# A change to a kernel

A Trainium2 kernel in raw Bass. Each change is traced through the code before it is run; then its result is given, and at the end why.

## The inputs

The reference program's inputs, by name, type and shape:

~~~text
x: float32 [32, 32, 128]
itok_B_0_63: int32 [32]
itok_B_0_2: int32 [32]
itok_B_0_7: int32 [32]
L0_cond_W: float32 [64, 128, 128]
L0_cond_b: float32 [64, 128]
L1_cond_W1: float32 [128, 32]
L1_cond_b1: float32 [32]
L1_cond_v: float32 [32]
L2_cond_weight: float32 [8, 128, 128]
L2_cond_bias: float32 [8, 128]
L3_cond_wi: float32 [512, 128]
L3_cond_wo: float32 [128, 512]
L3_cond_common_wi_a: float32 [16, 128]
L3_cond_common_wi_b: float32 [512, 16]
L3_cond_common_wo_a: float32 [16, 512]
L3_cond_common_wo_b: float32 [128, 16]
L3_cond_experts_wi_a: float32 [8, 16, 128]
L3_cond_experts_wi_b: float32 [8, 512, 16]
L3_cond_experts_wo_a: float32 [8, 16, 512]
L3_cond_experts_wo_b: float32 [8, 128, 16]
~~~

## The kernel

This version passes the check below. Parts that the changes do not touch are left out, as marked.

~~~python
from contextlib import ExitStack
import concourse.bass as bass
from concourse import mybir
F32 = mybir.dt.float32
F32R = mybir.dt.float32r
I32 = mybir.dt.int32
BF16 = mybir.dt.bfloat16
ALU = mybir.AluOpType
ACT = mybir.ActivationFunctionType
AX_X = mybir.AxisListType.X
P = 128
ALPHA = 2.0
NEG_INF = -1e30
CONSTS = (("ident", P), ("quad", P), ("dist", 32), ("own", 32), ("krow", 1), ("prow", 1))
def build_program(nc, x, ids, consts, W0, bias, w1, W2_t, wi_side, wo_side, common, out):
    B, S, D = x.shape
    NCAT = W0.shape[0]
    A = w1.shape[1] - 2
    E = W2_t.shape[1]
    R = common.shape[0]
    F = common.shape[1] // 2 - D
    Q = P // S
    NT = B // Q
    NG = NT // 2
    GB = 2 * Q
    HT = NT // 2
    HB = B // 2
    HN = HT * P
    NC = F // P
    assert D == P and S == 32 and A == 32 and E * R == P and HN == 512 and NT == 8 and NC == 4
    KB = NCAT + E
    CAT, TYPE, EXPERT = (slice(n * B, n * B + B) for n in range(3))
    PG = 3
    SG = GB - PG
    with ExitStack() as ctx:
        def sb(name, shape, dt=F32):
            return ctx.enter_context(nc.sbuf_tensor(name, shape, dt))
        def sem(name):
            return ctx.enter_context(nc.semaphore(name))
        bank = [ctx.enter_context(nc.psum_tensor(f"bank{i}", [P, 512], F32)) for i in range(8)]
        MIX0 = [bank[2], bank[3], bank[7], bank[5]]
        MIX = [bank[2], bank[3], bank[3], bank[2]]
        MIX2 = [bank[2], bank[3], bank[3], bank[2]]
        TURN1 = [bank[0], bank[1], bank[0], bank[1]]
        TURN = [bank[0], bank[1], bank[0], bank[1]]
        LOW2, OUT = bank[3], bank[4]
        RING = [bank[6], bank[7], bank[5]]
        consts_sb = sb("consts_sb", [P, sum(n for _, n in CONSTS)])
        cols, at = {}, 0
        for name, n in CONSTS:
            cols[name] = consts_sb[:, at:at + n]
            at += n
        ident = cols["ident"]
        quad = cols["quad"].rearrange("p (q s) -> p q s", q=Q)
        dist, own = cols["dist"], cols["own"]
        krow, prow = cols["krow"], cols["prow"]
        ids_sb = sb("ids_sb", [P, 3 * B], I32)
        ids_f = sb("ids_f", [P, 3 * B])
        oh_idf = sb("oh_idf", [KB, B])
        onehot = sb("onehot", [KB, NT, Q, S])
# ... lines 61 to 71 left out
        ex_mask = sb("ex_mask", [P, B])
        warm = sb("warm", [1, 1])
        busy = sb("busy", [P, 512], BF16)
        bias_rows = sb("bias_rows", [KB, 2 * D])
        w0_sb = sb("w0_sb", [P, B, D])
        w1_sb = sb("w1_sb", [P, A + 2])
        v_blocks = sb("v_blocks", [P, Q, S])
        w2_t = sb("w2_t", [P, E, D])
        w2_sel = sb("w2_sel", [P, B, D])
# ... lines 81 to 94 left out
        x1_t = sb("x1_t", [P, NT, P])
# ... lines 96 to 105 left out
        x2_t = sb("x2_t", [P, NT, P])
# ... lines 107 to 116 left out
        x_in = [sem(f"x_in{h}") for h in range(2)]
        w0_in = [sem(f"w0_in{g}") for g in range(NG)]
        w0_in_pool = [sem(f"w0_in_pool{g}") for g in range(NG)]
        ids_in, consts_in, w1_in, w2_in, bias_in, wi_in, wo_in, common_in = (sem(n) for n in (
            "ids_in", "consts_in", "w1_in", "w2_in", "bias_in", "wi_in", "wo_in", "common_in"))
        out_done = sem("out_done")
        w2_sel_pool = sem("w2_sel_pool")
        x0_turned, x1_turned, x2_turned, x3_turned = (sem(f"x{k}_turned") for k in range(4))
# ... lines 125 to 129 left out
        x0_t_ready, x1_t_ready, x2_t_ready, x3_hi_ready = (sem(n) for n in (
            "x0_t_ready", "x1_t_ready", "x2_t_ready", "x3_hi_ready"))
        warm_done, w2_sel_act, x0_t_ready_act, attn_ready, exp_ready = (sem(n) for n in (
            "warm_done", "w2_sel_act", "x0_t_ready_act", "attn_ready", "exp_ready"))
        hi_ready = {w: sem(w + "_hi_ready") for w in wide}
        low_hi_ready, hid_hi_ready, low2_hi_ready, mlp_copied = (sem(n) for n in (
            "low_hi_ready", "hid_hi_ready", "low2_hi_ready", "mlp_copied"))
# ... lines 137 to 139 left out
        mask_ready, cnt_step, cnt_ready, v_ready, wi_summed, wo_summed = (sem(n) for n in (
            "mask_ready", "cnt_step", "cnt_ready", "v_ready", "wi_summed", "wo_summed"))
# ... lines 142 to 144 left out
        probs_ready, den_ready, rden_ready, x2_ready, x3_ready, x3_lo_ready = (sem(n) for n in (
            "probs_ready", "den_ready", "rden_ready", "x2_ready", "x3_ready", "x3_lo_ready"))
        hid_used = sem("hid_used")
        low_m, low_lo_ready, hid_lo_ready, low2_m, low2_lo_ready, out_ready = (sem(n) for n in (
            "low_m", "low_lo_ready", "hid_lo_ready", "low2_m", "low2_lo_ready", "out_ready"))
        def tiles(g):
            return slice(2 * g, 2 * g + 2)
        def group_bank(b, w=P):
            return b[:, 0:2 * w].rearrange("p (t n) -> p t n", t=2)
        x_tok = x.rearrange("b s d -> (b s) d").rearrange("(t p) d -> p t d", p=P)
        out_tok = out.rearrange("b s d -> (b s) d").rearrange("(t p) d -> p t d", p=P)
        def gather_w0(eng, regs, b_first, landed):
            for k, reg in enumerate(regs):
                cat = eng.snap(reg, min_val=0, max_val=NCAT - 1)
                eng.dma_start(w0_sb[:, b_first + k, :], W0[bass.ds(cat, 1), :, :].rearrange("o d h -> (o d) h"))\
                   .then_inc(landed, 16)
        block = ctx.enter_context(nc.Block())
        @block.sync
        def _(sp):
            regs = [[sp.alloc_register(f"sp_cat{g}_{k}") for k in range(SG)] for g in range(2)]
            sp.load(regs[0], ids[0:1, 0:SG])
            gather_w0(sp, regs[0], 0, w0_in[0])
            sp.dma_start(w1_sb[:, :], w1).then_inc(w1_in, 16)
            for g in range(1, NG):
                sp.wait_ge(ids_in, 16)
                sp.load(regs[g % 2], ids_sb[0:1, GB * g:GB * g + SG])
                gather_w0(sp, regs[g % 2], GB * g, w0_in[g])
                if g == 1:
                    sp.dma_start(common_sb[:, :], common).then_inc(common_in, 16)
                    sp.dma_start(w2_t[:, :, :], W2_t).then_inc(w2_in, 16)
                    sp.dma_start(x0[:, HT:NT, :], x_tok[:, HT:NT, :]).then_inc(x_in[1], 16)
                    sp.dma_start(wi_side_sb[:, :], wi_side).then_inc(wi_in, 16)
            sp.dma_start(wo_side_sb[:, :], wo_side).then_inc(wo_in, 16)
            for h in range(2):
                for k in range(2):
                    g = 2 * h + k
                    sp.wait_ge(out_ready, g + 1)
                    sp.dma_start(out_tok[:, tiles(g), :], out_sb[:, tiles(g), :]).then_inc(out_done, 16)
            sp.wait_ge(out_done, 16 * NG)
        @block.gpsimd
        def _(pool):
            regs = [[pool.alloc_register(f"pool_cat{g}_{k}") for k in range(PG)] for g in range(2)]
            pool.load(regs[0], ids[0:1, SG:GB])
            gather_w0(pool, regs[0], SG, w0_in_pool[0])
            pool.wait_ge(ids_in, 16)
            for g in range(1, NG):
                pool.load(regs[g % 2], ids_sb[0:1, GB * g + SG:GB * g + GB])
                gather_w0(pool, regs[g % 2], GB * g + SG, w0_in_pool[g])
            ex_regs = [[pool.alloc_register(f"pool_ex{g}_{k}") for k in range(GB)] for g in range(2)]
            def select_w2(g):
                pool.load(ex_regs[g % 2], ids_sb[0:1, 2 * B + GB * g:2 * B + GB * g + GB])
                for k, reg in enumerate(ex_regs[g % 2], GB * g):
                    e = pool.snap(reg, min_val=0, max_val=E - 1)
                    pool.tensor_copy(w2_sel[:, k, :], w2_t[:, bass.ds(e, 1), :].rearrange("p o n -> p (o n)"))\
                        .then_inc(w2_sel_pool, 1)
            def weight_low(w):
                pool.wait_ge(hi_ready[w], 1)
                pool.tensor_tensor(split[w][1][:, :], wide[w], split[w][0][:, :].bitcast(F32), ALU.subtract)\
                    .then_inc(lo_ready[w], 1)
            pool.wait_ge(w2_in, 16)
            select_w2(1)
            weight_low("wi")
            weight_low("ewi_b")
            select_w2(2)
            weight_low("ewo_a")
            select_w2(3)
            weight_low("wo")
        @block.tensor
        def _(pe):
            def turn_x(src, g, b, done):
                for k in range(2):
                    mm = pe.transpose(b[:, k * P:k * P + P], src[:, 2 * g + k, 0:D], ident)
                mm.then_inc(done, 1)
            def keep_busy(n, b):
                for _ in range(n):
                    pe.matmul(b[:, :], busy[:, 0:P], busy[:, :], start=True, stop=True, skip_group_check=True)
            def turn_x0(h):
                pe.wait_ge(x_in[h], 16)
                for k in range(HT):
                    mm = pe.transpose(bank[5][:, k * P:k * P + P], x0[:, HT * h + k, :], ident)
                mm.then_inc(x0_turned, 1)
            def add_bias(g, b, k):
                for t in range(2):
                    pe.matmul(b[:, t * D:t * D + D], onehot[:, 2 * g + t, :, :].rearrange("k q s -> k (q s)"),
                              bias_rows[:, k * D:k * D + D], start=t == 0, stop=False, skip_group_check=True)
            def rows_times(src_t, w, b, g, done):
                for k in range(2):
                    for q in range(Q):
                        t = 2 * g + k
                        mm = pe.matmul(b[q * S:q * S + S, k * D:k * D + D], src_t[:, t, q * S:q * S + S],
                                       w[:, Q * t + q, :], start=False, stop=True, skip_group_check=True)
                mm.then_inc(done, 1)
            def layer0(g):
                pe.wait_ge(w0_in[g], 16 * SG)
                pe.wait_ge(w0_in_pool[g], 16 * PG)
                pe.wait_ge((x0_t_ready, x0_t_ready_act)[g // 2], 1)
                rows_times(x0_t, w0_sb, MIX0[g], g, l0_done)
            def turn_x1(g):
                pe.wait_ge(x1_ready, g + 1)
                turn_x(x1, g, TURN1[g], x1_turned)
            def attn_product(g):
                pe.wait_ge(x1_t_ready, g + 1)
                for q in range(Q):
                    mm = pe.matmul(MIX[g][q * S:q * S + S, 0:2 * S].rearrange("p (t l) -> p t l", t=2),
                                   w1_sb[:, 0:A], x1_t[:, tiles(g), q * S:q * S + S], start=True, stop=True)
                mm.then_inc(attn_in, 1)
            def score_product(g):
                pe.wait_ge(attn_ready, g + 1)
                pe.wait_ge(v_ready, 1)
                for q in range(Q):
                    mm = pe.matmul(MIX[g][q * S:q * S + S, 0:2 * S].rearrange("p (t l) -> p t l", t=2),
                                   v_blocks[:, q, :], attn[:, tiles(g), :], start=True, stop=True)
                mm.then_inc(scores_done, 1)
            def pool_rows(g):
                pe.wait_ge(probs_ready, g + 1)
                pe.wait_ge(ones_ready, 1)
                for k in range(2):
                    mm = pe.matmul(MIX[g][:, 256 * k:256 * k + D + 1],
                                   probs_b[:, 2 * g + k, :, :].rearrange("p q j -> p (q j)"),
                                   x1[:, 2 * g + k, 0:D + 1], start=True, stop=True)
                mm.then_inc(pooled, 1)
            def turn_x2(g):
                pe.wait_ge(x2_ready, 2 * (g + 1))
                turn_x(x2, g, TURN[g], x2_turned)
            def layer2(g):
                pe.wait_ge(x2_t_ready, g + 1)
                if g == 0:
                    pe.wait_ge(w2_sel_act, GB)
                else:
                    pe.wait_ge(w2_sel_pool, GB * g)
                rows_times(x2_t, w2_sel, MIX2[g], g, l2_done)
            def turn_x3(g):
                pe.wait_ge(x3_ready, g + 1)
                turn_x(x3, g, TURN[g], x3_turned)
            def three(acc, w, col, hi, lo, first, last):
                w_hi, w_lo = split[w]
                c = slice(col * P, col * P + P)
# ... lines 282 to 284 left out
            def ring(h, k):
                return RING[(5 * h + k) % 3][:, :]
            def half(a, h):
                return a[:, HN * h:HN * h + HN]
# ... lines 289 to 294 left out
            def low_rank(h):
                wait_ring(h, 0)
                pe.wait_ge(x3_hi_ready, 2 * (h + 1))
                pe.wait_ge(x3_lo_ready, 2 * (h + 1))
                three(ring(h, 0), "small", 0, half(x3_hi, h), half(x3_lo, h), True, True).then_inc(low_done, 1)
            def hidden_dense(h, c):
                wait_ring(h, c + 1)
                three(ring(h, c + 1), "wi", c, half(x3_hi, h), half(x3_lo, h), True, False)
            def hidden_low(h, c):
                if c == 0:
                    pe.wait_ge(low_hi_ready, h + 1)
                    pe.wait_ge(low_lo_ready, h + 1)
                three(ring(h, c + 1), "ewi_b", c, low_hi[0][h][:, :], low_lo[0][h][:, :], False, True)\
                    .then_inc(hid_done, 1)
            def out_low(h, c):
                pe.wait_ge(hid_hi_ready, 4 * h + c + 1)
                pe.wait_ge(hid_lo_ready, 4 * h + c + 1)
                if c == 0 and h == 1:
                    pe.wait_ge(low2_m, 1)
                mm = three(LOW2[:, :], "ewo_a", c, hid_hi[c][:, :], hid_lo[c][:, :], c == 0, c == NC - 1)
                if c == NC - 1:
                    mm.then_inc(low2_done, 1)
            def out_dense(h, c):
                if c == 0 and h == 1:
                    pe.wait_ge(mlp_copied, 2)
                mm = three(OUT[:, :], "wo", c, hid_hi[c][:, :], hid_lo[c][:, :], c == 0, False)
                mm.then_inc(hid_used, 1)
# ... lines 322 to 326 left out
            def turn_mlp(h):
                pe.wait_ge(x3_lo_ready, NG)
                for g in (2 * h, 2 * h + 1):
                    pe.wait_ge(mlp_copied, g + 1)
                    if h == 1:
                        pe.wait_ge(out_ready, g - 1)
                    for k in range(2):
                        t = 2 * (g % 2) + k
                        mm = pe.transpose(TURN[g][:, k * P:k * P + P], mlp_t[h][:, t * P:t * P + P], ident)
                    mm.then_inc(mlp_turned, 1)
# ... lines 337 to 340 left out
            def common_wo(c):
                mm = pe.matmul(bank[4][:, c * P:c * P + P], cwo_a[:, c * P:c * P + P], cwo_b, start=True, stop=True)
                if c == NC - 1:
                    mm.then_inc(wo_common, 1)
            pe.wait_ge(busy_ready, 1)
            keep_busy(8, bank[0])
            pe.wait_ge(consts_in, 16)
            turn_x0(0)
            pe.wait_ge(onehot_ready, 1)
            pe.wait_ge(bias_in, 16)
            add_bias(0, MIX0[0], 0)
            add_bias(1, MIX0[1], 0)
            keep_busy(3, bank[0])
            layer0(0)
            keep_busy(2, bank[1])
            turn_x1(0)
            keep_busy(1, bank[1])
            pe.wait_ge(w1_in, 16)
            attn_product(0)
            keep_busy(2, bank[1])
            layer0(1)
            score_product(0)
            keep_busy(1, bank[0])
# ... lines 364 to 373 left out
            pe.wait_ge(onehot_ready, 2)
            add_bias(2, MIX0[2], 0)
            turn_x0(1)
            for c in range(NC):
                common_wo(c)
            pool_rows(1)
            turn_x2(0)
            pe.wait_ge(x0_t_ready_act, 1)
            add_bias(3, MIX0[3], 0)
            pe.wait_ge(x2_ready, 2)
            add_bias(0, MIX2[0], 1)
            layer2(0)
            turn_x2(1)
            add_bias(1, MIX2[1], 1)
            turn_x3(0)
            layer2(1)
            layer0(2)
            turn_x3(1)
            layer0(3)
            pe.wait_ge(x3_lo_ready, 1)
            turn_x1(2)
            pe.wait_ge(hi_ready["small"], 1)
            pe.wait_ge(lo_ready["small"], 1)
            low_rank(0)
            pe.wait_ge(x3_ready, 2)
            attn_product(2)
            pe.wait_ge(hi_ready["wi"], 1)
            pe.wait_ge(lo_ready["wi"], 1)
            hidden_dense(0, 0)
            score_product(2)
            pe.wait_ge(x1_ready, 4)
            hidden_dense(0, 1)
            pe.wait_ge(x3_lo_ready, 2)
            turn_x1(3)
            hidden_dense(0, 2)
            attn_product(3)
            pe.wait_ge(hi_ready["ewi_b"], 1)
            pe.wait_ge(lo_ready["ewi_b"], 1)
            hidden_low(0, 0)
            pool_rows(2)
            hidden_low(0, 1)
            score_product(3)
            hidden_low(0, 2)
            turn_x2(2)
            hidden_dense(0, 3)
            add_bias(2, MIX2[2], 1)
            layer2(2)
            hidden_low(0, 3)
            turn_x3(2)
            pe.wait_ge(x3_ready, 3)
            pe.wait_ge(hi_ready["ewo_a"], 1)
            pe.wait_ge(lo_ready["ewo_a"], 1)
            out_low(0, 0)
            pool_rows(3)
            out_low(0, 1)
            out_low(0, 2)
            out_low(0, 3)
            turn_x2(3)
            add_bias(3, MIX2[3], 1)
            pe.wait_ge(hi_ready["wo"], 1)
            pe.wait_ge(lo_ready["wo"], 1)
            out_dense(0, 0)
            layer2(3)
            out_dense(0, 1)
            turn_x3(3)
            out_dense(0, 2)
            out_dense(0, 3)
            low_rank(1)
# ... lines 442 to 457 left out
            turn_mlp(1)
        @block.scalar
        def _(act):
            regs = [act.alloc_register(f"act_ex{k}") for k in range(GB)]
            def copy_turned(dst, b, g, col, turned, ready):
                act.wait_ge(turned, g + 1)
                act.copy(dst[:, tiles(g), :].rearrange("p t n -> p (t n)"), b[:, col:col + 2 * P]).then_inc(ready, 1)
            def select_w2(g):
                for k in range(GB):
                    e = act.snap(regs[GB * g + k], min_val=0, max_val=E - 1)
                    act.copy(w2_sel[:, GB * g + k, :], w2_t[:, bass.ds(e, 1), :].rearrange("p o n -> p (o n)"))\
                       .then_inc(w2_sel_act, 1)
            def copy_x0():
                act.wait_ge(x0_turned, 2)
                act.copy(x0_t[:, HT:NT, :].rearrange("p t n -> p (t n)"), bank[5][:, :]).then_inc(x0_t_ready_act, 1)
            def attn_tanh(g):
                act.wait_ge(attn_in, g + 1)
                act.activation(attn[:, tiles(g), :].rearrange("p t l -> p (t l)"), MIX[g][:, 0:2 * S], ACT.Tanh,
                               bias=w1_sb[:, A:A + 1]).then_inc(attn_ready, 1)
            def exp_scores(g):
                act.wait_ge(below_t_ready, g + 1)
                act.activation(probs_t[:, tiles(g), :].rearrange("p t l -> p (t l)"),
                               below_t[:, tiles(g), :].rearrange("p t l -> p (t l)"), ACT.Exp).then_inc(exp_ready, 1)
            def x3_high(g):
                act.wait_ge(x3_turned, g + 1)
                act.copy(x3_hi[:, 2 * P * g:2 * P * (g + 1)], TURN[g][:, 0:2 * P]).then_inc(x3_hi_ready, 1)
            def weight_high(w):
                act.copy(split[w][0][:, :], wide[w]).then_inc(hi_ready[w], 1)
            def low_high(k, h, m, ready, parts=1):
                for i in range(parts):
                    act.wait_ge(m, h + 1 + i)
                    c = slice(i * HN // parts, (i + 1) * HN // parts)
                    act.copy(low_hi[k][h][:, c], low[k][h][:, c]).then_inc(ready, 1)
            def hidden_high(h, c):
                act.wait_ge(hid_done, 4 * h + c + 1)
                if h == 1:
                    act.wait_ge(hid_used, c + 1)
                act.activation(hid_hi[c][:, :], RING[(5 * h + c + 1) % 3][:, :], ACT.Relu).then_inc(hid_hi_ready, 1)
            def copy_mlp(h):
                act.wait_ge(mlp_done, h + 1)
                for k in range(2):
                    c = slice(2 * P * k, 2 * P * (k + 1))
                    act.copy(mlp_t[h][:, c], OUT[:, c]).then_inc(mlp_copied, 1)
            act.dma_start(ids_sb[:, :], ids.partition_broadcast(P)).then_inc(ids_in, 16)
            act.dma_start(consts_sb[:, :], consts).then_inc(consts_in, 16)
            act.dma_start(x0[:, 0:HT, :], x_tok[:, 0:HT, :]).then_inc(x_in[0], 16)
            act.dma_start(bias_rows[:, :], bias).then_inc(bias_in, 16)
            act.wait_ge(ones_ready, 1)
            act.activation(warm[:, :], x1[0:1, 0, D:D + 1], ACT.Exp).then_inc(warm_done, 1)
            act.wait_ge(ids_in, 16)
            act.load(regs, ids_sb[0:1, 2 * B:2 * B + GB])
            copy_turned(x1_t, TURN1[0], 0, 0, x1_turned, x1_t_ready)
            attn_tanh(0)
            copy_turned(x1_t, TURN1[1], 1, 0, x1_turned, x1_t_ready)
            exp_scores(0)
            attn_tanh(1)
            act.wait_ge(w2_in, 16)
            select_w2(0)
            exp_scores(1)
            copy_x0()
            copy_turned(x2_t, TURN[0], 0, 0, x2_turned, x2_t_ready)
            act.wait_ge(wi_in, 16)
            weight_high("small")
            copy_turned(x2_t, TURN[1], 1, 0, x2_turned, x2_t_ready)
            act.wait_ge(wi_summed, 1)
            weight_high("wi")
            x3_high(0)
            weight_high("ewi_b")
            x3_high(1)
            copy_turned(x1_t, TURN1[2], 2, 0, x1_turned, x1_t_ready)
            act.wait_ge(wo_in, 16)
            weight_high("ewo_a")
            attn_tanh(2)
            low_high(0, 0, low_m, low_hi_ready)
            copy_turned(x1_t, TURN1[3], 3, 0, x1_turned, x1_t_ready)
            exp_scores(2)
            act.wait_ge(wo_summed, 1)
            weight_high("wo")
            attn_tanh(3)
            hidden_high(0, 0)
            hidden_high(0, 1)
            copy_turned(x2_t, TURN[2], 2, 0, x2_turned, x2_t_ready)
            exp_scores(3)
            hidden_high(0, 2)
            x3_high(2)
            hidden_high(0, 3)
            copy_turned(x2_t, TURN[3], 3, 0, x2_turned, x2_t_ready)
            x3_high(3)
            low_high(1, 0, low2_m, low2_hi_ready)
            low_high(0, 1, low_m, low_hi_ready)
# ... lines 548 to 553 left out
        def _(dve):
            def copy_x0():
                dve.wait_ge(x0_turned, 1)
                dve.tensor_copy(x0_t[:, 0:HT, :].rearrange("p t n -> p (t n)"), bank[5][:, :]).then_inc(x0_t_ready, 1)
            def make_x1(g):
                dve.wait_ge(l0_done, g + 1)
                dve.wait_ge(x_in[g // 2], 16)
                dve.tensor_tensor(x1[:, tiles(g), 0:D], group_bank(MIX0[g]), x0[:, tiles(g), :], ALU.add)\
                   .then_inc(x1_ready, 1)
            def below_top(g):
                t = tiles(g)
                dve.wait_ge(scores_done, g + 1)
                dve.scalar_tensor_tensor(out=scores[:, t, :], in0=hidden[:, t, :], scalar=NEG_INF,
                                         in1=group_bank(MIX[g], S), op0=ALU.mult, op1=ALU.add).then_inc(masked, 1)
                dve.wait_ge(masked, g + 1)
                dve.tensor_reduce(top[:, t], scores[:, t, :], AX_X, ALU.max).then_inc(top_ready, 1)
                dve.wait_ge(top_ready, g + 1)
                dve.tensor_tensor(below[:, t, :], scores[:, t, :], top[:, t].unsqueeze(2).to_broadcast([P, 2, S]),
                                  ALU.subtract).then_inc(below_ready, 1)
                dve.wait_ge(below_ready, g + 1)
                dve.transpose(below_t[:, t, :].rearrange("p t l -> p (t l)"),
                              below[:, t, :].rearrange("p t l -> p (t l)")).then_inc(below_t_ready, 1)
            def block_probs(g):
                dve.wait_ge(exp_ready, g + 1)
                for k in range(2):
                    ins = dve.tensor_tensor(probs_b[:, 2 * g + k, :, :],
                                            probs_t[:, 2 * g + k, :].unsqueeze(1).to_broadcast([P, Q, S]),
                                            quad[:, :, :], ALU.mult)
                ins.then_inc(probs_ready, 1)
            def make_den(g):
                t = tiles(g)
                dve.wait_ge(pooled, g + 1)
                dve.tensor_tensor(den[:, t], MIX[g][:, :].rearrange("p (t n) -> p t n", t=2)[:, :, D],
                                  cnt[:, t], ALU.mult).then_inc(den_ready, 1)
                dve.wait_ge(den_ready, g + 1)
                dve.reciprocal(rden[:, t], den[:, t]).then_inc(rden_ready, 1)
            def make_x2(g):
                dve.wait_ge(rden_ready, g + 1)
                for k in range(2):
                    dve.scalar_tensor_tensor(out=x2[:, 2 * g + k, :], in0=MIX[g][:, 256 * k:256 * k + D],
                                             scalar=rden[:, 2 * g + k:2 * g + k + 1], in1=x1[:, 2 * g + k, 0:D],
                                             op0=ALU.mult, op1=ALU.add).then_inc(x2_ready, 1)
            def make_x3(g):
                dve.wait_ge(l2_done, g + 1)
                dve.tensor_tensor(x3[:, tiles(g), :], group_bank(MIX2[g]), x2[:, tiles(g), :], ALU.add)\
                   .then_inc(x3_ready, 1)
            def x3_low(g):
                c = slice(2 * P * g, 2 * P * (g + 1))
                dve.wait_ge(x3_hi_ready, g + 1)
                dve.tensor_tensor(x3_lo[:, c], TURN[g][:, 0:2 * P], x3_hi[:, c].bitcast(F32), ALU.subtract)\
                   .then_inc(x3_lo_ready, 1)
            def add_common(w_sum, w_t, b, done, ready):
                dve.wait_ge(done, 1)
                dve.scalar_tensor_tensor(out=w_sum[:, :], in0=b[:, :], scalar=ALPHA, in1=w_t[:, 0:F],
                                         op0=ALU.mult, op1=ALU.add).then_inc(ready, 1)
# ... lines 609 to 612 left out
            def mask_low(k, h, b, done, m, parts=1):
                dve.wait_ge(done, h + 1)
                n = HB // parts
                for i in range(parts):
                    c = slice(i * n * S, (i + 1) * n * S)
                    dve.tensor_tensor(low[k][h][:, c].rearrange("p (b s) -> p b s", s=S),
                                      b[:, c].rearrange("p (b s) -> p b s", s=S),
                                      ex_mask[:, HB * h + i * n:HB * h + i * n + n].unsqueeze(2).to_broadcast([P, n, S]),
                                      ALU.mult).then_inc(m, 1)
            def low_low(k, h, hi_ready, ready, parts=1):
                for i in range(parts):
                    dve.wait_ge(hi_ready, h + 1 + i)
                    c = slice(i * HN // parts, (i + 1) * HN // parts)
                    dve.tensor_tensor(low_lo[k][h][:, c], low[k][h][:, c], low_hi[k][h][:, c].bitcast(F32),
                                      ALU.subtract).then_inc(ready, 1)
            def hidden_lo(h, c):
                dve.wait_ge(hid_hi_ready, 4 * h + c + 1)
                dve.scalar_tensor_tensor(out=hid_lo[c][:, :], in0=RING[(5 * h + c + 1) % 3][:, :], scalar=0.0,
                                         in1=hid_hi[c][:, :].bitcast(F32), op0=ALU.max, op1=ALU.subtract)\
                   .then_inc(hid_lo_ready, 1)
# ... lines 633 to 638 left out
            dve.memset(x1[:, :, D:D + 2], 1.0).then_inc(ones_ready, 1)
            dve.wait_ge(ids_in, 16)
            dve.tensor_copy(oh_idf[0:NCAT, :], ids_sb[0:NCAT, CAT]).then_inc(idf_ready, 1)
            dve.tensor_copy(oh_idf[NCAT:KB, :], ids_sb[NCAT:KB, EXPERT]).then_inc(idf_ready, 1)
            dve.tensor_copy(ids_f[:, :], ids_sb[:, :]).then_inc(idf_ready, 1)
            dve.wait_ge(consts_in, 16)
            dve.wait_ge(idf_ready, 2)
            for h in range(2):
                dve.tensor_scalar(onehot[:, HT * h:HT * h + HT, :, :].rearrange("p t q s -> p (t q) s"),
                                  oh_idf[:, HB * h:HB * h + HB].unsqueeze(2).to_broadcast([KB, HB, S]),
                                  krow[0:KB, :], None, ALU.is_equal).then_inc(onehot_ready, 1)
            dve.wait_ge(idf_ready, 3)
            dve.tensor_tensor(ty_own[:, :, :], ids_f[:, TYPE].rearrange("p (t q) -> p t q", q=Q),
                              quad[:, :, 0].unsqueeze(1).to_broadcast([P, NT, Q]), ALU.mult).then_inc(ty_step, 1)
            copy_x0()
            dve.wait_ge(ty_step, 1)
            dve.tensor_reduce(ty[:, :], ty_own[:, :, :], AX_X, ALU.add).then_inc(ty_step, 1)
            dve.wait_ge(ty_step, 2)
            for n, op in enumerate((ALU.is_equal, ALU.is_equal, ALU.is_ge)):
                dve.tensor_scalar(is_ty[:, n, :], ty[:, :], float(n), None, op).then_inc(ty_step, 1)
            dve.wait_ge(ty_step, 5)
            dve.tensor_tensor(hide_sign[:, :], is_ty[:, 0, :], is_ty[:, 1, :], ALU.subtract).then_inc(mask_step, 1)
            dve.wait_ge(mask_step, 1)
            dve.tensor_tensor(hide_side[:, :, :], hide_sign[:, :].unsqueeze(2).to_broadcast([P, NT, S]),
                              dist.unsqueeze(1).to_broadcast([P, NT, S]), ALU.mult).then_inc(mask_step, 1)
            dve.tensor_tensor(hide_own[:, :, :], is_ty[:, 2, :].unsqueeze(2).to_broadcast([P, NT, S]),
                              own.unsqueeze(1).to_broadcast([P, NT, S]), ALU.mult).then_inc(mask_step, 1)
            dve.wait_ge(mask_step, 3)
            dve.scalar_tensor_tensor(out=hidden[:, :, :], in0=hide_side[:, :, :], scalar=0.0, in1=hide_own[:, :, :],
                                     op0=ALU.is_gt, op1=ALU.add).then_inc(mask_ready, 1)
            make_x1(0)
            dve.wait_ge(w1_in, 16)
            dve.tensor_scalar(v_blocks[:, :, :], quad, w1_sb[:, A + 1:A + 2], None, ALU.mult).then_inc(v_ready, 1)
            dve.wait_ge(mask_ready, 1)
            dve.tensor_reduce(n_hidden[:, :], hidden[:, :, :], AX_X, ALU.add).then_inc(cnt_step, 1)
            dve.wait_ge(cnt_step, 1)
            dve.tensor_scalar(cnt[:, :], n_hidden[:, :], -1.0, float(S), ALU.mult, ALU.add).then_inc(cnt_ready, 1)
            make_x1(1)
            below_top(0)
# ... lines 678 to 698 left out
            dve.scalar_tensor_tensor(out=ex_mask[:, :], in0=ex_off[:, :], scalar=float(1 - R), in1=ex_le[:, :],
                                     op0=ALU.is_ge, op1=ALU.mult).then_inc(ex_ready, 1)
            dve.wait_ge(ex_ready, 1)
            mask_low(0, 0, RING[0], low_done, low_m)
            below_top(2)
            low_low(0, 0, low_hi_ready, low_lo_ready)
            block_probs(2)
            dve.wait_ge(wo_in, 16)
            add_common(wo_sum, wo_side_sb, bank[4], wo_common, wo_summed)
            make_den(2)
            make_x2(2)
            hidden_lo(0, 0)
            below_top(3)
            hidden_lo(0, 1)
            block_probs(3)
            make_x3(2)
            hidden_lo(0, 2)
            x3_low(2)
            hidden_lo(0, 3)
            make_den(3)
            make_x2(3)
            make_x3(3)
            mask_low(1, 0, LOW2, low2_done, low2_m)
            x3_low(3)
            low_low(1, 0, low2_hi_ready, low2_lo_ready)
# ... lines 724 to 732 left out
def kernel(x, itok_B_0_63, itok_B_0_2, itok_B_0_7, L0_cond_W, L0_cond_b, L1_cond_W1, L1_cond_b1, L1_cond_v,
# ... lines 734 to 740 left out
    S = x.shape[1]
    ncat, D = L0_cond_b.shape
    E = L2_cond_bias.shape[0]
    F = L3_cond_wi.shape[0]
    p = _np.arange(P)[:, None]
    l = _np.arange(S)[None, :]
    j = p % S
    parts = {"ident": _np.eye(P), "quad": p // S == _np.arange(P)[None, :] // S, "dist": l - j, "own": l == j,
             "krow": _np.where(p < ncat, p, p - ncat), "prow": p}
    consts = _np.concatenate([parts[name] for name, _ in CONSTS], axis=1).astype(_np.float32)
    bias = _np.zeros((ncat + E, 2 * D), L0_cond_b.dtype)
    bias[:ncat, :D] = L0_cond_b
    bias[ncat:, D:] = L2_cond_bias
    def by_chunk(w):
        return _np.asarray(w).reshape(F // P, P, -1).transpose(1, 0, 2).reshape(P, -1)
    def expert_t(w):
        return _np.asarray(w).transpose(0, 2, 1).reshape(P, -1)
    spread = lambda w: _np.tile(_np.asarray(w), P // S)[:, None]
    arrays = {
        "x": x,
        "ids": _np.concatenate([itok_B_0_63, itok_B_0_2, itok_B_0_7])[None, :],
        "consts": consts,
        "W0": L0_cond_W,
        "bias": bias,
        "w1": _np.concatenate([L1_cond_W1, spread(L1_cond_b1), spread(L1_cond_v)], axis=1),
        "W2_t": _np.asarray(L2_cond_weight).transpose(2, 0, 1),
        "wi_side": _np.concatenate([_np.asarray(L3_cond_wi).T, expert_t(L3_cond_experts_wi_b),
                                    _np.asarray(L3_cond_experts_wi_a).reshape(P, D).T,
# ... lines 769 to 776 left out
    dram = {name: nc.dram_tensor(name + "_dram", a.shape, _mybir.dt.from_np(a.dtype), kind="ExternalInput").ap()
            for name, a in arrays.items()}
    out = nc.dram_tensor("out_dram", tuple(x.shape), _mybir.dt.from_np(_np.dtype("float32")), kind="ExternalOutput").ap()
    build_program(nc, out=out, **dram)
# ... lines 781 to 783 left out
~~~

## The check

Each version is built for the chip and then run in the instruction-level simulator with its race detector on. The run must end, and the outputs must be finite and agree with the reference within bounds. A version can fail by a data race, a semaphore race, a deadlock, NaN or inf, wrong values, a read of memory that it has not written, or a refusal by the build. The simulator fills memory that was never written with NaN and refuses most reads of bytes that still belong to an earlier tile. The race detector takes semaphore waits and drains, with what follows from them, as order. Queue order serves between TensorE's matmuls and transposes, except in the row-tile case below; on another engine it does not order a compute instruction's write after an earlier compute instruction's read, whatever the distance. It also counts as data races, when nothing orders them, two engines on one PSUM bank and 32-partition quadrant, reads included; two matmuls from different row tiles of one tiling mode into one bank and quadrant; and two Pool instructions in which different Q7 cores both read or both write the same 16 partitions, the cores being counted from each operand's start partition. A wait on an engine's compute instruction covers its earlier compute instructions. Most reads of SBUF or PSUM bytes last written under another tensor's name are refused, padding included.

## Change 1, to the kernel above

~~~diff
--- before.py
+++ after.py
@@ -11,11 +11,12 @@
 P = 128
 ALPHA = 2.0
 NEG_INF = -1e30
-CONSTS = (("ident", P), ("quad", P), ("dist", 32), ("own", 32), ("krow", 1), ("prow", 1))
-def build_program(nc, x, ids, consts, W0, bias, w1, W2_t, wi_side, wo_side, common, out):
+FIRST = (("ident", P), ("quad", P), ("dist", 32), ("own", 32), ("krow", 1), ("prow", 1),
+         ("bias", 2 * P), ("w1", 32), ("b1", 1), ("v", 1))
+def build_program(nc, x, ids, first, W0, W2_t, wi_side, wo_side, common, out):
     B, S, D = x.shape
     NCAT = W0.shape[0]
-    A = w1.shape[1] - 2
+    A = dict(FIRST)["w1"]
     E = W2_t.shape[1]
     R = common.shape[0]
     F = common.shape[1] // 2 - D
@@ -32,6 +33,7 @@
     CAT, TYPE, EXPERT = (slice(n * B, n * B + B) for n in range(3))
     PG = 3
     SG = GB - PG
+    AW = GB + 2
     with ExitStack() as ctx:
         def sb(name, shape, dt=F32):
             return ctx.enter_context(nc.sbuf_tensor(name, shape, dt))
@@ -40,20 +42,21 @@
         bank = [ctx.enter_context(nc.psum_tensor(f"bank{i}", [P, 512], F32)) for i in range(8)]
         MIX0 = [bank[2], bank[3], bank[7], bank[5]]
         MIX = [bank[2], bank[3], bank[3], bank[2]]
-        MIX2 = [bank[2], bank[3], bank[3], bank[2]]
+        MIX2 = [bank[2], bank[3], bank[4], bank[2]]
         TURN1 = [bank[0], bank[1], bank[0], bank[1]]
         TURN = [bank[0], bank[1], bank[0], bank[1]]
         LOW2, OUT = bank[3], bank[4]
         RING = [bank[6], bank[7], bank[5]]
-        consts_sb = sb("consts_sb", [P, sum(n for _, n in CONSTS)])
+        first_sb = sb("first_sb", [P, sum(n for _, n in FIRST)])
         cols, at = {}, 0
-        for name, n in CONSTS:
-            cols[name] = consts_sb[:, at:at + n]
+        for name, n in FIRST:
+            cols[name] = first_sb[:, at:at + n]
             at += n
         ident = cols["ident"]
         quad = cols["quad"].rearrange("p (q s) -> p q s", q=Q)
         dist, own = cols["dist"], cols["own"]
         krow, prow = cols["krow"], cols["prow"]
+        bias_rows = cols["bias"][0:KB, :]
         ids_sb = sb("ids_sb", [P, 3 * B], I32)
         ids_f = sb("ids_f", [P, 3 * B])
         oh_idf = sb("oh_idf", [KB, B])
@@ -72,9 +75,7 @@
         ex_mask = sb("ex_mask", [P, B])
         warm = sb("warm", [1, 1])
         busy = sb("busy", [P, 512], BF16)
-        bias_rows = sb("bias_rows", [KB, 2 * D])
         w0_sb = sb("w0_sb", [P, B, D])
-        w1_sb = sb("w1_sb", [P, A + 2])
         v_blocks = sb("v_blocks", [P, Q, S])
         w2_t = sb("w2_t", [P, E, D])
         w2_sel = sb("w2_sel", [P, B, D])
@@ -117,8 +118,8 @@
         x_in = [sem(f"x_in{h}") for h in range(2)]
         w0_in = [sem(f"w0_in{g}") for g in range(NG)]
         w0_in_pool = [sem(f"w0_in_pool{g}") for g in range(NG)]
-        ids_in, consts_in, w1_in, w2_in, bias_in, wi_in, wo_in, common_in = (sem(n) for n in (
-            "ids_in", "consts_in", "w1_in", "w2_in", "bias_in", "wi_in", "wo_in", "common_in"))
+        ids_in, first_in, w2_in, wi_in, wo_in, common_in = (sem(n) for n in (
+            "ids_in", "first_in", "w2_in", "wi_in", "wo_in", "common_in"))
         out_done = sem("out_done")
         w2_sel_pool = sem("w2_sel_pool")
         x0_turned, x1_turned, x2_turned, x3_turned = (sem(f"x{k}_turned") for k in range(4))
@@ -164,7 +165,6 @@
             regs = [[sp.alloc_register(f"sp_cat{g}_{k}") for k in range(SG)] for g in range(2)]
             sp.load(regs[0], ids[0:1, 0:SG])
             gather_w0(sp, regs[0], 0, w0_in[0])
-            sp.dma_start(w1_sb[:, :], w1).then_inc(w1_in, 16)
             for g in range(1, NG):
                 sp.wait_ge(ids_in, 16)
                 sp.load(regs[g % 2], ids_sb[0:1, GB * g:GB * g + SG])
@@ -190,10 +190,12 @@
             for g in range(1, NG):
                 pool.load(regs[g % 2], ids_sb[0:1, GB * g + SG:GB * g + GB])
                 gather_w0(pool, regs[g % 2], GB * g + SG, w0_in_pool[g])
-            ex_regs = [[pool.alloc_register(f"pool_ex{g}_{k}") for k in range(GB)] for g in range(2)]
+            ex_regs = [[pool.alloc_register(f"pool_ex{g}_{k}") for k in range(n)] for g, n in enumerate((GB, 2 * GB - AW))]
             def select_w2(g):
-                pool.load(ex_regs[g % 2], ids_sb[0:1, 2 * B + GB * g:2 * B + GB * g + GB])
-                for k, reg in enumerate(ex_regs[g % 2], GB * g):
+                regs = ex_regs[g == 1]
+                first = AW if g == 1 else GB * g
+                pool.load(regs, ids_sb[0:1, 2 * B + first:2 * B + GB * g + GB])
+                for k, reg in enumerate(regs, first):
                     e = pool.snap(reg, min_val=0, max_val=E - 1)
                     pool.tensor_copy(w2_sel[:, k, :], w2_t[:, bass.ds(e, 1), :].rearrange("p o n -> p (o n)"))\
                         .then_inc(w2_sel_pool, 1)
@@ -246,7 +248,7 @@
                 pe.wait_ge(x1_t_ready, g + 1)
                 for q in range(Q):
                     mm = pe.matmul(MIX[g][q * S:q * S + S, 0:2 * S].rearrange("p (t l) -> p t l", t=2),
-                                   w1_sb[:, 0:A], x1_t[:, tiles(g), q * S:q * S + S], start=True, stop=True)
+                                   cols["w1"], x1_t[:, tiles(g), q * S:q * S + S], start=True, stop=True)
                 mm.then_inc(attn_in, 1)
             def score_product(g):
                 pe.wait_ge(attn_ready, g + 1)
@@ -268,10 +270,9 @@
                 turn_x(x2, g, TURN[g], x2_turned)
             def layer2(g):
                 pe.wait_ge(x2_t_ready, g + 1)
-                if g == 0:
-                    pe.wait_ge(w2_sel_act, GB)
-                else:
-                    pe.wait_ge(w2_sel_pool, GB * g)
+                pe.wait_ge(w2_sel_act, AW if g else GB)
+                if g:
+                    pe.wait_ge(w2_sel_pool, GB * (g + 1) - AW)
                 rows_times(x2_t, w2_sel, MIX2[g], g, l2_done)
             def turn_x3(g):
                 pe.wait_ge(x3_ready, g + 1)
@@ -344,20 +345,16 @@
                     mm.then_inc(wo_common, 1)
             pe.wait_ge(busy_ready, 1)
             keep_busy(8, bank[0])
-            pe.wait_ge(consts_in, 16)
+            pe.wait_ge(first_in, 16)
             turn_x0(0)
             pe.wait_ge(onehot_ready, 1)
-            pe.wait_ge(bias_in, 16)
             add_bias(0, MIX0[0], 0)
+            layer0(0)
             add_bias(1, MIX0[1], 0)
-            keep_busy(3, bank[0])
-            layer0(0)
-            keep_busy(2, bank[1])
             turn_x1(0)
             keep_busy(1, bank[1])
-            pe.wait_ge(w1_in, 16)
             attn_product(0)
-            keep_busy(2, bank[1])
+            keep_busy(1, bank[1])
             layer0(1)
             score_product(0)
             keep_busy(1, bank[0])
@@ -374,35 +371,34 @@
             pe.wait_ge(onehot_ready, 2)
             add_bias(2, MIX0[2], 0)
             turn_x0(1)
-            for c in range(NC):
-                common_wo(c)
+            common_wo(0)
             pool_rows(1)
             turn_x2(0)
-            pe.wait_ge(x0_t_ready_act, 1)
-            add_bias(3, MIX0[3], 0)
             pe.wait_ge(x2_ready, 2)
             add_bias(0, MIX2[0], 1)
             layer2(0)
             turn_x2(1)
             add_bias(1, MIX2[1], 1)
+            common_wo(1)
             turn_x3(0)
             layer2(1)
             layer0(2)
             turn_x3(1)
+            pe.wait_ge(x0_t_ready_act, 1)
+            add_bias(3, MIX0[3], 0)
             layer0(3)
-            pe.wait_ge(x3_lo_ready, 1)
-            turn_x1(2)
             pe.wait_ge(hi_ready["small"], 1)
             pe.wait_ge(lo_ready["small"], 1)
             low_rank(0)
-            pe.wait_ge(x3_ready, 2)
-            attn_product(2)
+            turn_x1(2)
             pe.wait_ge(hi_ready["wi"], 1)
             pe.wait_ge(lo_ready["wi"], 1)
             hidden_dense(0, 0)
-            score_product(2)
+            pe.wait_ge(x3_ready, 2)
+            attn_product(2)
             pe.wait_ge(x1_ready, 4)
             hidden_dense(0, 1)
+            score_product(2)
             pe.wait_ge(x3_lo_ready, 2)
             turn_x1(3)
             hidden_dense(0, 2)
@@ -410,32 +406,34 @@
             pe.wait_ge(hi_ready["ewi_b"], 1)
             pe.wait_ge(lo_ready["ewi_b"], 1)
             hidden_low(0, 0)
+            score_product(3)
+            hidden_low(0, 1)
             pool_rows(2)
-            hidden_low(0, 1)
-            score_product(3)
+            common_wo(2)
+            common_wo(3)
             hidden_low(0, 2)
+            hidden_dense(0, 3)
             turn_x2(2)
-            hidden_dense(0, 3)
+            pe.wait_ge(wo_summed, 1)
             add_bias(2, MIX2[2], 1)
+            hidden_low(0, 3)
             layer2(2)
-            hidden_low(0, 3)
-            turn_x3(2)
-            pe.wait_ge(x3_ready, 3)
             pe.wait_ge(hi_ready["ewo_a"], 1)
             pe.wait_ge(lo_ready["ewo_a"], 1)
             out_low(0, 0)
             pool_rows(3)
+            turn_x3(2)
             out_low(0, 1)
             out_low(0, 2)
-            out_low(0, 3)
             turn_x2(3)
             add_bias(3, MIX2[3], 1)
+            out_low(0, 3)
+            layer2(3)
             pe.wait_ge(hi_ready["wo"], 1)
             pe.wait_ge(lo_ready["wo"], 1)
             out_dense(0, 0)
-            layer2(3)
+            turn_x3(3)
             out_dense(0, 1)
-            turn_x3(3)
             out_dense(0, 2)
             out_dense(0, 3)
             low_rank(1)
@@ -458,14 +456,14 @@
             turn_mlp(1)
         @block.scalar
         def _(act):
-            regs = [act.alloc_register(f"act_ex{k}") for k in range(GB)]
-            def copy_turned(dst, b, g, col, turned, ready):
+            regs = [act.alloc_register(f"act_ex{k}") for k in range(AW)]
+            def copy_turned(dst, b, g, turned, ready):
                 act.wait_ge(turned, g + 1)
-                act.copy(dst[:, tiles(g), :].rearrange("p t n -> p (t n)"), b[:, col:col + 2 * P]).then_inc(ready, 1)
-            def select_w2(g):
-                for k in range(GB):
-                    e = act.snap(regs[GB * g + k], min_val=0, max_val=E - 1)
-                    act.copy(w2_sel[:, GB * g + k, :], w2_t[:, bass.ds(e, 1), :].rearrange("p o n -> p (o n)"))\
+                act.copy(dst[:, tiles(g), :].rearrange("p t n -> p (t n)"), b[:, 0:2 * P]).then_inc(ready, 1)
+            def select_w2(first, last):
+                for k in range(first, last):
+                    e = act.snap(regs[k], min_val=0, max_val=E - 1)
+                    act.copy(w2_sel[:, k, :], w2_t[:, bass.ds(e, 1), :].rearrange("p o n -> p (o n)"))\
                        .then_inc(w2_sel_act, 1)
             def copy_x0():
                 act.wait_ge(x0_turned, 2)
@@ -473,7 +471,7 @@
             def attn_tanh(g):
                 act.wait_ge(attn_in, g + 1)
                 act.activation(attn[:, tiles(g), :].rearrange("p t l -> p (t l)"), MIX[g][:, 0:2 * S], ACT.Tanh,
-                               bias=w1_sb[:, A:A + 1]).then_inc(attn_ready, 1)
+                               bias=cols["b1"]).then_inc(attn_ready, 1)
             def exp_scores(g):
                 act.wait_ge(below_t_ready, g + 1)
                 act.activation(probs_t[:, tiles(g), :].rearrange("p t l -> p (t l)"),
@@ -499,49 +497,49 @@
                     c = slice(2 * P * k, 2 * P * (k + 1))
                     act.copy(mlp_t[h][:, c], OUT[:, c]).then_inc(mlp_copied, 1)
             act.dma_start(ids_sb[:, :], ids.partition_broadcast(P)).then_inc(ids_in, 16)
-            act.dma_start(consts_sb[:, :], consts).then_inc(consts_in, 16)
+            act.dma_start(first_sb[:, :], first).then_inc(first_in, 16)
             act.dma_start(x0[:, 0:HT, :], x_tok[:, 0:HT, :]).then_inc(x_in[0], 16)
-            act.dma_start(bias_rows[:, :], bias).then_inc(bias_in, 16)
             act.wait_ge(ones_ready, 1)
             act.activation(warm[:, :], x1[0:1, 0, D:D + 1], ACT.Exp).then_inc(warm_done, 1)
             act.wait_ge(ids_in, 16)
-            act.load(regs, ids_sb[0:1, 2 * B:2 * B + GB])
-            copy_turned(x1_t, TURN1[0], 0, 0, x1_turned, x1_t_ready)
+            act.load(regs, ids_sb[0:1, 2 * B:2 * B + AW])
+            copy_turned(x1_t, TURN1[0], 0, x1_turned, x1_t_ready)
             attn_tanh(0)
-            copy_turned(x1_t, TURN1[1], 1, 0, x1_turned, x1_t_ready)
+            copy_turned(x1_t, TURN1[1], 1, x1_turned, x1_t_ready)
             exp_scores(0)
             attn_tanh(1)
             act.wait_ge(w2_in, 16)
-            select_w2(0)
+            select_w2(0, GB)
             exp_scores(1)
+            select_w2(GB, AW)
             copy_x0()
-            copy_turned(x2_t, TURN[0], 0, 0, x2_turned, x2_t_ready)
+            copy_turned(x2_t, TURN[0], 0, x2_turned, x2_t_ready)
             act.wait_ge(wi_in, 16)
             weight_high("small")
-            copy_turned(x2_t, TURN[1], 1, 0, x2_turned, x2_t_ready)
+            copy_turned(x2_t, TURN[1], 1, x2_turned, x2_t_ready)
             act.wait_ge(wi_summed, 1)
             weight_high("wi")
             x3_high(0)
             weight_high("ewi_b")
             x3_high(1)
-            copy_turned(x1_t, TURN1[2], 2, 0, x1_turned, x1_t_ready)
+            copy_turned(x1_t, TURN1[2], 2, x1_turned, x1_t_ready)
+            low_high(0, 0, low_m, low_hi_ready)
+            attn_tanh(2)
             act.wait_ge(wo_in, 16)
             weight_high("ewo_a")
-            attn_tanh(2)
-            low_high(0, 0, low_m, low_hi_ready)
-            copy_turned(x1_t, TURN1[3], 3, 0, x1_turned, x1_t_ready)
+            copy_turned(x1_t, TURN1[3], 3, x1_turned, x1_t_ready)
             exp_scores(2)
-            act.wait_ge(wo_summed, 1)
-            weight_high("wo")
             attn_tanh(3)
             hidden_high(0, 0)
             hidden_high(0, 1)
-            copy_turned(x2_t, TURN[2], 2, 0, x2_turned, x2_t_ready)
+            copy_turned(x2_t, TURN[2], 2, x2_turned, x2_t_ready)
             exp_scores(3)
             hidden_high(0, 2)
+            act.wait_ge(wo_summed, 1)
+            weight_high("wo")
+            hidden_high(0, 3)
             x3_high(2)
-            hidden_high(0, 3)
-            copy_turned(x2_t, TURN[3], 3, 0, x2_turned, x2_t_ready)
+            copy_turned(x2_t, TURN[3], 3, x2_turned, x2_t_ready)
             x3_high(3)
             low_high(1, 0, low2_m, low2_hi_ready)
             low_high(0, 1, low_m, low_hi_ready)
@@ -641,12 +639,13 @@
             dve.tensor_copy(oh_idf[0:NCAT, :], ids_sb[0:NCAT, CAT]).then_inc(idf_ready, 1)
             dve.tensor_copy(oh_idf[NCAT:KB, :], ids_sb[NCAT:KB, EXPERT]).then_inc(idf_ready, 1)
             dve.tensor_copy(ids_f[:, :], ids_sb[:, :]).then_inc(idf_ready, 1)
-            dve.wait_ge(consts_in, 16)
+            dve.wait_ge(first_in, 16)
             dve.wait_ge(idf_ready, 2)
             for h in range(2):
                 dve.tensor_scalar(onehot[:, HT * h:HT * h + HT, :, :].rearrange("p t q s -> p (t q) s"),
                                   oh_idf[:, HB * h:HB * h + HB].unsqueeze(2).to_broadcast([KB, HB, S]),
                                   krow[0:KB, :], None, ALU.is_equal).then_inc(onehot_ready, 1)
+            dve.tensor_scalar(v_blocks[:, :, :], quad, cols["v"], None, ALU.mult).then_inc(v_ready, 1)
             dve.wait_ge(idf_ready, 3)
             dve.tensor_tensor(ty_own[:, :, :], ids_f[:, TYPE].rearrange("p (t q) -> p t q", q=Q),
                               quad[:, :, 0].unsqueeze(1).to_broadcast([P, NT, Q]), ALU.mult).then_inc(ty_step, 1)
@@ -658,6 +657,7 @@
                 dve.tensor_scalar(is_ty[:, n, :], ty[:, :], float(n), None, op).then_inc(ty_step, 1)
             dve.wait_ge(ty_step, 5)
             dve.tensor_tensor(hide_sign[:, :], is_ty[:, 0, :], is_ty[:, 1, :], ALU.subtract).then_inc(mask_step, 1)
+            make_x1(0)
             dve.wait_ge(mask_step, 1)
             dve.tensor_tensor(hide_side[:, :, :], hide_sign[:, :].unsqueeze(2).to_broadcast([P, NT, S]),
                               dist.unsqueeze(1).to_broadcast([P, NT, S]), ALU.mult).then_inc(mask_step, 1)
@@ -666,9 +666,6 @@
             dve.wait_ge(mask_step, 3)
             dve.scalar_tensor_tensor(out=hidden[:, :, :], in0=hide_side[:, :, :], scalar=0.0, in1=hide_own[:, :, :],
                                      op0=ALU.is_gt, op1=ALU.add).then_inc(mask_ready, 1)
-            make_x1(0)
-            dve.wait_ge(w1_in, 16)
-            dve.tensor_scalar(v_blocks[:, :, :], quad, w1_sb[:, A + 1:A + 2], None, ALU.mult).then_inc(v_ready, 1)
             dve.wait_ge(mask_ready, 1)
             dve.tensor_reduce(n_hidden[:, :], hidden[:, :, :], AX_X, ALU.add).then_inc(cnt_step, 1)
             dve.wait_ge(cnt_step, 1)
@@ -700,23 +697,23 @@
                                      op0=ALU.is_ge, op1=ALU.mult).then_inc(ex_ready, 1)
             dve.wait_ge(ex_ready, 1)
             mask_low(0, 0, RING[0], low_done, low_m)
+            low_low(0, 0, low_hi_ready, low_lo_ready)
             below_top(2)
-            low_low(0, 0, low_hi_ready, low_lo_ready)
             block_probs(2)
+            hidden_lo(0, 0)
+            below_top(3)
+            make_den(2)
+            make_x2(2)
             dve.wait_ge(wo_in, 16)
             add_common(wo_sum, wo_side_sb, bank[4], wo_common, wo_summed)
-            make_den(2)
-            make_x2(2)
-            hidden_lo(0, 0)
-            below_top(3)
             hidden_lo(0, 1)
             block_probs(3)
+            hidden_lo(0, 2)
             make_x3(2)
-            hidden_lo(0, 2)
-            x3_low(2)
-            hidden_lo(0, 3)
             make_den(3)
             make_x2(3)
+            hidden_lo(0, 3)
+            x3_low(2)
             make_x3(3)
             mask_low(1, 0, LOW2, low2_done, low2_m)
             x3_low(3)
@@ -745,24 +742,22 @@
     p = _np.arange(P)[:, None]
     l = _np.arange(S)[None, :]
     j = p % S
+    repeat = lambda w: _np.tile(_np.asarray(w), P // S)[:, None]
+    bias = _np.zeros((P, 2 * D), L0_cond_b.dtype)
+    bias[:ncat, :D] = L0_cond_b
+    bias[ncat:ncat + E, D:] = L2_cond_bias
     parts = {"ident": _np.eye(P), "quad": p // S == _np.arange(P)[None, :] // S, "dist": l - j, "own": l == j,
-             "krow": _np.where(p < ncat, p, p - ncat), "prow": p}
-    consts = _np.concatenate([parts[name] for name, _ in CONSTS], axis=1).astype(_np.float32)
-    bias = _np.zeros((ncat + E, 2 * D), L0_cond_b.dtype)
-    bias[:ncat, :D] = L0_cond_b
-    bias[ncat:, D:] = L2_cond_bias
+             "krow": _np.where(p < ncat, p, p - ncat), "prow": p,
+             "bias": bias, "w1": L1_cond_W1, "b1": repeat(L1_cond_b1), "v": repeat(L1_cond_v)}
     def by_chunk(w):
         return _np.asarray(w).reshape(F // P, P, -1).transpose(1, 0, 2).reshape(P, -1)
     def expert_t(w):
         return _np.asarray(w).transpose(0, 2, 1).reshape(P, -1)
-    spread = lambda w: _np.tile(_np.asarray(w), P // S)[:, None]
     arrays = {
         "x": x,
         "ids": _np.concatenate([itok_B_0_63, itok_B_0_2, itok_B_0_7])[None, :],
-        "consts": consts,
+        "first": _np.concatenate([_np.asarray(parts[name], _np.float32) for name, _ in FIRST], axis=1),
         "W0": L0_cond_W,
-        "bias": bias,
-        "w1": _np.concatenate([L1_cond_W1, spread(L1_cond_b1), spread(L1_cond_v)], axis=1),
         "W2_t": _np.asarray(L2_cond_weight).transpose(2, 0, 1),
         "wi_side": _np.concatenate([_np.asarray(L3_cond_wi).T, expert_t(L3_cond_experts_wi_b),
                                     _np.asarray(L3_cond_experts_wi_a).reshape(P, D).T,
~~~

### Trace

1. Hunks in order.
- `CONSTS` becomes `FIRST`: bias, w1, b1 and v join one tensor of 612 columns.
- `AW = GB + 2` = 10 (Q=4, B=32, GB=8).
- `MIX2[2]` moves from bank 3 to bank 4, which is also `OUT` and the `common_wo` target.
- `first_sb` replaces `consts_sb`, `bias_rows` and `w1_sb`; `first_in` replaces three semaphores; two DMAs go.
- Pool `select_w2`: rows 10..15 for g=1, new register lists.
- `attn_product` reads `cols["w1"]`; `layer2` gets new counts.
- TensorE order: reshuffled; `common_wo` now 0, 1, then 2, 3 much later; `pe.wait_ge(x3_lo_ready, 1)` and `pe.wait_ge(x3_ready, 3)` removed; `pe.wait_ge(wo_summed, 1)` added.
- ScalarE: `select_w2(0, GB)`, `select_w2(GB, AW)`, reorder.
- VectorE: `v_blocks` and `make_x1(0)` earlier, late reorder.
- Host: `bias` padded to P rows, packed into `first`.

2. Left out in part: `common_wi`, `finish`, `out_expert`, `three`, `wait_ring`, `weight_low`'s semaphores, TensorE lines 364 to 373, VectorE lines 678 to 698.

3. Packed constants. TensorE waits `first_in` 16 before `turn_x0(0)`; VectorE waits before `onehot` and `v_blocks`. ScalarE reads `cols["b1"]` after `attn_in`, raised by a TensorE matmul issued after that wait. `bias[ncat:ncat + E, D:]` fills rows below KB. All are covered by the one DMA.

4. `w2_sel` counts. ScalarE writes rows 0..9, 10 increments. Pool g=1: `regs = ex_regs[True]`, 2·8−10 = 6 registers, load columns 64+10..64+16, six values, rows 10..15. g=2 and g=3: `ex_regs[0]`, 8 registers, rows 16..23 and 24..31. Pool totals 6, 14, 22. `layer2` waits `GB*(g+1) - AW` = 6, 14, 22, and `w2_sel_act` 8 for g=0, 10 after. They match. The reload of `ex_regs[0]` for g=3 has `weight_low("ewo_a")` between; the Trainium skill does not say how register reloads order against queued instructions.

5. Early TensorE. `add_bias(0)`, `layer0(0)` on bank 2, `add_bias(1)` on bank 3: separate banks, so the `start=t == 0` clear of one does not touch the other. The removed `keep_busy` blocks carry no waits.

6. Bank 5. `add_bias(3, MIX0[3], 0)` keeps `pe.wait_ge(x0_t_ready_act, 1)`. `hidden_dense(0, 1)` writes ring (0,2) = bank 5 after `pe.wait_ge(x1_ready, 4)`. Bank 7 (`hidden_dense(0, 0)`) follows `turn_x1(2)`, which waits `x1_ready` 3. Closed by those waits.

7. Bank 0, lost `x3_lo_ready` 1 before `turn_x1(2)`. Does VectorE `x3_low(0)` still read bank 0? `low_rank(0)` now precedes and waits `x3_lo_ready` 2·(0+1) = 2, which covers it. Later, `turn_x2(2)` follows `attn_product(2)`'s `x1_t_ready` 3; `turn_x3(2)` follows `layer2(2)`'s `x2_t_ready` 3. Bank 1: `turn_x2(3)` follows `x1_t_ready` 4, `turn_x3(3)` follows `x2_t_ready` 4.

8. Bank 3. `attn_product(2)` after `x3_ready` 2; `score_product(2)` waits `attn_ready` 3; `pool_rows(2)` waits `probs_ready` 3, whose chain passes `below_top(2)`. `out_low(0, 0)` writes `LOW2` = bank 3 without `x3_ready` 3. With `MIX2[2]` on bank 4 the last reader of bank 3 is `make_x2(2)`, covered by `turn_x2(2)`'s `x2_ready` 6.

9. Bank 2. `score_product(3)` waits `attn_ready` 4; `pool_rows(3)` waits `probs_ready` 4; `add_bias(3, MIX2[3], 1)` follows `turn_x2(3)`'s `x2_ready` 8. `attn_product(3)` overwrites what `make_x3(0)` read, covered by `x3_ready` 2. In `add_bias(1, MIX2[1], 1)`, `turn_x2(1)` waits `x2_ready` 4 first.

10. Bank 4, first use. `common_wo(0..3)` each have `start=True` on their own 128 columns. The Trainium skill, "PSUM — Partial Sum Buffer", states that such a start clears written-bits, not data, so earlier chunks survive. `wo_common` is raised at c=3, and matmuls complete in program order. `add_common` reads after it; `add_bias(2, MIX2[2], 1)` waits `wo_summed` 1. `layer2(2)` accumulates onto the bias, with `hidden_low(0, 3)` between on ring (0,4) = bank 7.

11. Bank 4, second handover. VectorE `make_x3(2)` reads `group_bank(MIX2[2])` after `l2_done` 3. `out_dense(0, 0)` writes `OUT[:, :]` with first = True and, for h=0, no wait of its own. What orders it? `turn_x3(2)` waits `x3_ready` 3 and stands after `pool_rows(3)`, before `out_dense(0, 0)`. That wait closes it.

12. Deadlock, TensorE against VectorE and ScalarE, late section.
- `low_rank(0)` needs `x3_hi_ready` 2: ScalarE `x3_high(1)` precedes `copy_turned(x1_t, TURN1[2])`. It needs `x3_lo_ready` 2; the position of `x3_low(1)` is in the hidden VectorE lines.
- ScalarE `low_high(0,0)` needs `low_m` 1 from `mask_low`, needing `low_done` 1: issued. VectorE `low_low` needs `low_hi_ready` 1, behind `copy_turned` 2, needing `turn_x1(2)`: directly after `low_rank`.
- `attn_tanh(2)`, `score_product(2)`, `below_top(2)` follow. ScalarE `copy_turned` 3 needs `turn_x1(3)`, issued after `score_product(2)`. `exp_scores(2)`, then `block_probs(2)`.
- `attn_tanh(3)` needs `attn_product(3)`; `hidden_high(0,0)` needs `hidden_low(0,0)`; `score_product(3)` needs `attn_ready` 4: met.
- VectorE `hidden_lo(0,0)`, `below_top(3)`, `make_den(2)` (needs `pool_rows(2)`), `make_x2(2)`, `add_common` (needs `common_wo(3)`).
- `hidden_dense(0, 3)` reuses bank 7, read by `hidden_high(0,0)` and `hidden_lo(0,0)`, both earlier in their queues than anything needing `turn_x2(2)`.
- ScalarE `copy_turned(x2_t, 2)` needs `turn_x2(2)`; `layer2(2)` then proceeds. `out_low(0,0)` needs hi/lo 1 and Pool `ewo_a`.
- `pool_rows(3)` needs `block_probs(3)`, behind `hidden_lo(0,1)` and `exp_scores(3)`: met. `turn_x3(2)` needs `make_x3(2)`, behind `hidden_lo(0,2)`, needing `hidden_high(0,2)`: met.
- `turn_x2(3)` needs `make_x2(3)`, which precedes `hidden_lo(0,3)`. `out_low(0,3)` needs lo 4, from `hidden_lo(0,3)`, needing `hidden_high(0,3)`. `layer2(3)` needs `copy_turned` 3, behind `x3_high(2)`: met.
No cycle in the printed lines.

13. Pool order. `weight_low("wi")`, `"ewi_b"`, `select_w2(2)`, `"ewo_a"`, `select_w2(3)`, `"wo"`: each high half arrives before TensorE needs the matching count. `weight_high("wo")` needs `wo_summed`, raised before `hidden_lo(0,1)`.

14. VectorE early. `make_x1(0)` waits `l0_done` 1, needing `x0_t_ready` from `copy_x0`, which stands earlier, and `onehot_ready` 1. `hide_side` still waits `mask_step` 1. `cols["v"]` is a fp32 [128,1] scalar starting at partition 0 like `quad`.

15. Two readers on one bank. `hidden_lo` waits `hid_hi_ready`, `x3_low` waits `x3_hi_ready`; `make_x1(3)` on bank 5 follows `layer0(3)`, after ScalarE's copy. `make_den(2)` on bank 3 follows `attn_tanh(2)` through `pooled`.

16. Weighing. No printed access is left unordered, counts agree and no cycle appears. The riskiest new access is `out_dense(0, 0)` writing bank 4 after `make_x3(2)` reads it, closed by `pe.wait_ge(x3_ready, g + 1)` in `turn_x3(2)`. Residual risk lies in the hidden `wait_ring`, `common_wi` and VectorE lines. The version should pass.

Verdict before the run: it passes the check (chance of passing: 77 in 100).

### Result

The version passed the check.

## Why change 1 passed

A near version failed with a data race:

~~~text
PsumBankConflict: PSUM bank conflict (core 0): Activation READ(bank0) and the earlier PE WRITE(bank0) both use PSUM bank 0, partitions 0-31, and nothing orders them: the earlier instruction is PE instruction #76 and engine Activation is only synchronized with PE instructions through #74.
Prior Instruction I-623 :  PE Matmult out=[dt.float32@bank0_set+384:[[512, 128], [1, 128]]] in=[dt.float32@first_sb_set+450:[[612, 72], [1, 128]], dt.float32@onehot_set+128:[[1024, 72], [1, 128]]] start_tensor_calc=False stop_tensor_calc=False tile_size=(128, 128) tile_position=(0, 0) 
[cut]
~~~

From that version to this one:

~~~diff
--- before.py
+++ after.py
@@ -43,7 +43,7 @@
         MIX0 = [bank[2], bank[3], bank[7], bank[5]]
         MIX = [bank[2], bank[3], bank[3], bank[2]]
+        MIX2 = [bank[2], bank[3], bank[4], bank[2]]
         TURN1 = [bank[0], bank[1], bank[0], bank[1]]
         TURN = [bank[0], bank[1], bank[0], bank[1]]
-        MIX2 = [b[:, 2 * P:] for b in TURN]
         LOW2, OUT = bank[3], bank[4]
         RING = [bank[6], bank[7], bank[5]]
@@ -375,4 +375,5 @@
             pool_rows(1)
             turn_x2(0)
+            pe.wait_ge(x2_ready, 2)
             add_bias(0, MIX2[0], 1)
             layer2(0)
@@ -394,4 +395,5 @@
             pe.wait_ge(lo_ready["wi"], 1)
             hidden_dense(0, 0)
+            pe.wait_ge(x3_ready, 2)
             attn_product(2)
             pe.wait_ge(x1_ready, 4)
@@ -408,9 +410,10 @@
             hidden_low(0, 1)
             pool_rows(2)
-            hidden_low(0, 2)
             common_wo(2)
             common_wo(3)
+            hidden_low(0, 2)
             hidden_dense(0, 3)
             turn_x2(2)
+            pe.wait_ge(wo_summed, 1)
             add_bias(2, MIX2[2], 1)
             hidden_low(0, 3)
@@ -702,8 +705,8 @@
             make_den(2)
             make_x2(2)
-            block_probs(3)
-            hidden_lo(0, 1)
             dve.wait_ge(wo_in, 16)
             add_common(wo_sum, wo_side_sb, bank[4], wo_common, wo_summed)
+            hidden_lo(0, 1)
+            block_probs(3)
             hidden_lo(0, 2)
             make_x3(2)
~~~

The version holds because every PSUM bank changes hands behind a semaphore wait. The most exposed place is the home of `MIX2`, the second-layer accumulator.

The near version had `MIX2 = [b[:, 2 * P:] for b in TURN]`. `turn_x2(0)` raises `x2_turned`, ScalarE `copy_turned` reads bank 0, and the next TensorE work, `add_bias(0, MIX2[0], 1)`, writes the same bank with no wait on that copy. The message fits: I-623 writes `bank0_set+384` = 256 + 128 (t=1), reads `first_sb_set+450` = 322 + 128 (bias, k=1) and `onehot_set+128`. ScalarE was synchronized through #74, and the write is #76. The columns are disjoint, but the rule, from the message and the Trainium skill, "PSUM — Partial Sum Buffer", is per bank and quadrant: such a collision raises a hardware error.

Here `MIX2 = [bank[2], bank[3], bank[4], bank[2]]` keeps the bias writes off the `TURN` banks. The readers of the banks used instead are closed by the `x2_ready` waits in `turn_x2(g)` (the line `pe.wait_ge(x2_ready, 2)` repeats the one for g=0), the `x3_ready` 2 wait in `turn_x3(1)` (the line `pe.wait_ge(x3_ready, 2)` before `attn_product(2)` repeats it), and `pe.wait_ge(wo_summed, 1)`, the wait this change added for bank 4. `out_dense(0, 0)` overwrites bank 4 only after `turn_x3(2)` waits `x3_ready` 3. No run is shown of this `MIX2` without these waits; the simulator pass settles nothing about the chip.

The trace in hindsight. The forecast was right. Steps 10 and 11 decided it: bank 4 passes through `wo_summed` 1 and `x3_ready` 3. Step 12 rested on left-out lines (`wait_ring`, the place of `x3_low(1)`), as did step 13 for the Pool low halves; the run ends, which settles both for the simulator. Step 4's doubt on reloading `ex_regs[0]` is settled there too. No step set `add_bias` into `MIX2[g]` against ScalarE's read of `TURN[g]`, the pair behind the near failure; the distinct banks close it.

To carry over. When an accumulator is moved to another PSUM bank, list every engine that touches that bank at any column, and find the wait between each earlier reader and the first new matmul write; disjoint columns give no protection.
